# A change to a kernel

A Trainium2 kernel in raw Bass. Each change is traced through the code before it is run; then its result is given, and at the end why.

## The inputs

From the reference program:

~~~python
kernel_name = 'mk_dlrm_tower_d1_rec_r8_270b8a'
~~~

The reference program's inputs, by name, type and shape:

~~~text
dense_ctx: float32 [2048, 16]
ids: int32 [2048, 27]
tbl_0: float32 [12500, 128]
tbl_1: float32 [1250, 128]
tbl_2: float32 [1250, 128]
tbl_3: float32 [125000, 128]
tbl_4: float32 [1250, 128]
tbl_5: float32 [1000, 128]
tbl_6: float32 [12500, 128]
tbl_7: float32 [1250, 128]
tbl_8: float32 [1250, 128]
tbl_9: float32 [12500, 128]
tbl_10: float32 [1250, 128]
tbl_11: float32 [1000, 128]
tbl_12: float32 [12500, 128]
tbl_13: float32 [12500, 128]
tbl_14: float32 [1250, 128]
tbl_15: float32 [1000, 128]
tbl_16: float32 [12500, 128]
tbl_17: float32 [1000, 128]
tbl_18: float32 [1000, 128]
tbl_19: float32 [12500, 128]
tbl_20: float32 [1250, 128]
tbl_21: float32 [12500, 128]
tbl_22: float32 [1250, 128]
tbl_23: float32 [1250, 128]
tbl_24: float32 [1000, 128]
tbl_25: float32 [1000, 128]
tbl_26: float32 [1000, 128]
W_top1: float32 [367, 512]
b_top1: float32 [512]
W_top2: float32 [512, 256]
b_top2: float32 [256]
W_top3: float32 [256, 1]
~~~

## The kernel

This version passes the check below.

~~~python
import numpy as np
SAMPLES, DIM, FEATURES, DENSE = 2048, 128, 27, 16
TILE, TILES_PER_SLAB = 128, 4
SLAB = TILE * TILES_PER_SLAB
SLABS = SAMPLES // SLAB
GROUPS, GROUP = 4, 32
HALF = GROUP // 2
PICKED_ROWS = {5: 1000, 11: 1000, 15: 1000, 17: 1000, 18: 1000, 24: 1000, 25: 1000, 26: 1000}
PICKED = list(PICKED_ROWS)
GATHERED = [f for f in range(FEATURES) if f not in PICKED]
NP, NG = len(PICKED), len(GATHERED)
ORDER = GATHERED + PICKED
CHUNK = 125
CHUNKS = [PICKED_ROWS[f] // CHUNK for f in PICKED]
FIRST = [sum(CHUNKS[:k]) for k in range(NP)]
ALL = sum(CHUNKS)
SHIFTS = (FEATURES - 1) // 2
WRAPPED = FEATURES + SHIFTS
PARTS = 3
ANCHORS = FEATURES // PARTS
PAIRS = ANCHORS * SHIFTS
DENSE_IN = [8, 8, 0]
PART_ROWS = [PAIRS + d for d in DENSE_IN]
H1, H2 = 512, 256
H1C, H2C = H1 // 128, H2 // 128
PER_BANK = 4
BANKFULS = [GATHERED[a:a + PER_BANK] for a in range(0, NG, PER_BANK)]
NB = len(BANKFULS)
RING = 7
RAW = 2
RAW_SIZE = max(CHUNKS) * DIM
LAST_PIECES = [(0, 2), (2, 3), (3, 4)]
MLP = H1C + H2C + 1
TRIPS = [(s, 0, TILES_PER_SLAB) for s in range(SLABS - 1)] + [(SLABS - 1, a, b) for a, b in LAST_PIECES]
WHOLE = SLABS - 1
TURN, PICK, DOTS, LAYER = range(4)
def turn(tile, *banks):
    return [(TURN, tile, j) for j in banks]
def pick_of(*features):
    return [(PICK, 0, k) for k in features]
def dots_of(tile, *halves):
    return [(DOTS, tile, h) for h in halves]
def layer_of(*results, piece=None):
    return [(LAYER, piece, m) for m in results]
BANKS = range(NB)
BEFORE = -1
FIRST_STEPS = (turn(1, 0, 1) + dots_of(0, 0, 1) + turn(1, 2, 3, 4) + pick_of(0) + dots_of(1, 0, 1) + pick_of(1)
               + turn(2, *BANKS) + pick_of(2) + dots_of(2, 0) + pick_of(3) + dots_of(2, 1) + pick_of(4)
               + turn(3, *BANKS) + pick_of(5, 6) + dots_of(3, 0) + pick_of(7) + dots_of(3, 1))
STEPS = (turn(0, 0, 1) + pick_of(0) + turn(0, 2, 3, 4) + pick_of(1) + dots_of(0, 0, 1) + layer_of(0)
         + turn(1, 0, 1) + layer_of(1) + turn(1, 2, 3, 4) + pick_of(2) + dots_of(1, 0) + pick_of(3) + dots_of(1, 1)
         + turn(2, 0, 1) + layer_of(2) + turn(2, 2, 3, 4) + pick_of(4) + dots_of(2, 0) + layer_of(3) + pick_of(5)
         + dots_of(2, 1)
         + turn(3, 0, 1) + layer_of(4) + turn(3, 2, 3, 4) + pick_of(6) + dots_of(3, 0) + pick_of(7) + dots_of(3, 1)
         + layer_of(5, 6))
LAST_STEPS = (turn(0, *BANKS) + dots_of(0, 0, 1) + layer_of(0, 1)
              + turn(1, 0, 1) + layer_of(2) + turn(1, 2, 3, 4) + layer_of(3) + dots_of(1, 0) + layer_of(4)
              + dots_of(1, 1) + layer_of(5, 6)
              + turn(2, *BANKS) + dots_of(2, 0, 1) + layer_of(0, 1, 2, 3, 4, 5, piece=0)
              + turn(3, *BANKS) + layer_of(6, piece=0) + dots_of(3, 0, 1) + layer_of(*range(MLP), piece=1)
              + layer_of(*range(MLP), piece=2))
EARLY = 2
def first_layer_rows():
    rows = []
    dense = FEATURES * (FEATURES - 1) // 2
    for part in range(PARTS):
        for i in range(part * ANCHORS, (part + 1) * ANCHORS):
            for k in range(1, SHIFTS + 1):
                a, b = sorted((ORDER[i], ORDER[(i + k) % FEATURES]))
                rows.append(b * (b - 1) // 2 + a)
        rows += range(dense, dense + DENSE_IN[part])
        dense += DENSE_IN[part]
    return rows
def dense_by_trip(dense):
    tiles = dense.reshape(SLABS, TILES_PER_SLAB, GROUPS, GROUP, DENSE)
    return np.concatenate([tiles[s, a:b].transpose(3, 1, 0, 2).reshape(DENSE, -1) for s, a, b in TRIPS], axis=1)
def constants():
    ident = np.eye(128, dtype=np.float32)
    row_of = np.concatenate([n * np.arange(CHUNK)[:, None] + np.arange(n)[None, :] for n in CHUNKS], axis=1)
    spread = np.repeat(np.eye(NP, dtype=np.float32)[:, :, None], CHUNK, axis=2).reshape(NP, NP * CHUNK)
    return ident, row_of.astype(np.float32), np.ascontiguousarray(spread)
def build(nc, ids, picked_ids, tables, denseT, w1, b1, w2, b2, w3, ident_in, row_of_in, spread_in, out):
    from contextlib import ExitStack
    import concourse.bass as bass
    from concourse import mybir
    from concourse.alu_op_type import AluOpType as ALU
    F32, F16, F32R, I32, U32 = mybir.dt.float32, mybir.dt.float16, mybir.dt.float32r, mybir.dt.int32, mybir.dt.uint32
    ACT = mybir.ActivationFunctionType
    grams = nc.dram_tensor("grams", [FEATURES, WRAPPED, SLAB], F32, kind="Internal").ap()
    last_grams = [nc.dram_tensor(f"last_grams{i}", [FEATURES, WRAPPED, (b - a) * TILE], F32, kind="Internal").ap()
                  for i, (a, b) in enumerate(LAST_PIECES)]
    Q = SLAB // GROUPS
    ctx = ExitStack()
    with ctx:
        def sb(name, shape, dt=F32):
            return ctx.enter_context(nc.sbuf_tensor(name, shape, dt))
        def pb(name):
            return ctx.enter_context(nc.psum_tensor(name, [128, 512], F32))
        def sem(name):
            return ctx.enter_context(nc.semaphore(name))
        ident = sb("ident", [128, 128])
        row_of = sb("row_of", [CHUNK, ALL])
        spread = sb("spread", [NP, NP * CHUNK], F16)
        pids = sb("pids", [NP, SAMPLES], F16)
        index = sb("index", [128, TILES_PER_SLAB, FEATURES], I32)
        rows = sb("rows", [128, 2, NG, DIM])
        hi = sb("hi", [CHUNK, ALL * DIM], F32R)
        lo = sb("lo", [CHUNK, ALL * DIM], F32R)
        onehot = sb("onehot", [CHUNK, RING, SLAB], F32R)
        pickedT = sb("pickedT", [128, 2, NP, SLAB])
        eT = sb("eT", [128, TILE, FEATURES])
        z = sb("z", [128, FEATURES, Q])
        raw = z[:, :, :].rearrange("p j q -> p (j q)")
        zT = sb("zT", [max(PART_ROWS), PARTS, SLAB])
        w1s = sb("w1s", [max(PART_ROWS), PARTS, H1])
        w2s = sb("w2s", [128, H1C, H2])
        w3s = sb("w3s", [128, H2C])
        b1s = sb("b1s", [128, H1C])
        b2s = sb("b2s", [128, H2C])
        h1 = sb("h1", [128, H1C, SLAB])
        h2 = sb("h2", [128, H2C, SLAB])
        ys = sb("ys", [1, SLAB])
        spread_raw = zT[0:NP, :, :].rearrange("p a b -> p (a b)")[:, 0:NP * CHUNK]
        near = h2[0:CHUNK, :, :]
        pids_raw = h1[0:NP, :, :].rearrange("p a b -> p (a b)").bitcast(I32)
        turned = [pb(f"turned{k}") for k in range(2)]
        idb = [pb(f"idb{k}") for k in range(2)]
        pick = pb("pick")
        dots = [pb(f"dots{k}") for k in range(2)]
        layer = pb("layer")
        first_banks = [pick, layer]
        index_loaded = [sem(f"index_loaded{t}") for t in range(TILES_PER_SLAB)]
        gathered = [sem(f"gathered{k}") for k in range(2)]
        ident_loaded = sem("ident_loaded")
        small_loaded = sem("small_loaded")
        weights_loaded = sem("weights_loaded")
        raw_loaded = [sem(f"raw_loaded{k}") for k in range(RAW)]
        hi_split, lo_split = sem("hi_split"), sem("lo_split")
        ids_ready, ids_near, dots_cleared = sem("ids_ready"), sem("ids_near"), sem("dots_cleared")
        turned_filled, turned_copied = sem("turned_filled"), sem("turned_copied")
        vector_turned_copied = sem("vector_turned_copied")
        idb_filled = sem("idb_filled")
        onehot_ready, onehot_used = sem("onehot_ready"), sem("onehot_used")
        pick_copied, picked_placed = sem("pick_copied"), sem("picked_placed")
        dots_filled, dots_copied = sem("dots_filled"), sem("dots_copied")
        grams_stored, zT_loaded = sem("grams_stored"), sem("zT_loaded")
        layer_filled, layer_copied = sem("layer_filled"), sem("layer_copied")
        y_stored, table_in = sem("y_stored"), sem("table_in")
        waited = sem("waited")
        def raw_of(k):
            return raw[0:CHUNK, (k % RAW) * RAW_SIZE:(k % RAW) * RAW_SIZE + CHUNKS[k] * DIM]
        def table_of(k):
            return slice(FIRST[k] * DIM, (FIRST[k] + CHUNKS[k]) * DIM)
        def layer_place(trip, m):
            if not isinstance(trip, int) or trip < WHOLE:
                return layer, slice(0, SLAB)
            _, t0, t1 = TRIPS[trip]
            return [layer, pick, idb[0], idb[1]][(MLP * (trip - WHOLE) + m) % 4], slice(t0 * TILE, t1 * TILE)
        def shared(t, j):
            m = NB * t + j + 1
            return NB * TILES_PER_SLAB * WHOLE + (m + 1) // 2, m // 2
        def used_before(i):
            return i - RING if i >= RING else max(j for j in range(ALL) if j % RING == i) - ALL
        GRAM_STORES, ZT_LOADS = 2 * GROUPS, PARTS + 2
        block = ctx.enter_context(nc.Block())
        @block.gpsimd
        def _(pool):
            def slab(s, first):
                for t in range(TILES_PER_SLAB):
                    n = s * TILES_PER_SLAB + t
                    pool.wait_ge(index_loaded[t], 16 * (s + 1))
                    if not (first and t < 2):
                        pool.wait_ge(turned_filled, NB * (n - 1))
                    pool.sem_inc(waited, 1)
                    for a, f in enumerate(GATHERED):
                        pool.indirect_dma_start(
                            rows[:, t % 2, a, :], None, tables[f],
                            bass.IndirectOffsetOnAxis(ap=index[:, t, f:f + 1].bitcast(U32), axis=0),
                        ).then_inc(gathered[t % 2], 16)
            slab(0, True)
            with pool.Fori(1, SLABS) as s:
                slab(s, False)
        @block.sync
        def _(sp):
            by_tile = ids.rearrange("(n p) f -> p n f", p=TILE)
            tables_by_row = [tables[f].rearrange("(p c) d -> p (c d)", c=c) for f, c in zip(PICKED, CHUNKS)]
            for t in range(TILES_PER_SLAB):
                sp.dma_start(index[:, t, :], by_tile[:, t, :]).then_inc(index_loaded[t], 16)
                if t < RAW:
                    sp.dma_start(raw_of(t), tables_by_row[t]).then_inc(raw_loaded[t], 16)
            for k in range(RAW, NP):
                sp.wait_ge(hi_split, k - RAW + 1)
                sp.wait_ge(lo_split, k - RAW + 1)
                sp.dma_start(raw_of(k), tables_by_row[k]).then_inc(raw_loaded[k % RAW], 16)
            at = 0
            for part, r in enumerate(PART_ROWS):
                sp.dma_start(w1s[0:r, part, :], w1[at:at + r, :]).then_inc(weights_loaded, 16)
                at += r
            sp.dma_start(w2s[:, :, :], w2.rearrange("(c p) n -> p c n", p=128)).then_inc(weights_loaded, 16)
            sp.dma_start(w3s[:, :], w3).then_inc(weights_loaded, 16)
            sp.dma_start(b1s[:, :], b1).then_inc(weights_loaded, 16)
            sp.dma_start(b2s[:, :], b2).then_inc(weights_loaded, 16)
            def next_indices(s):
                for t in range(TILES_PER_SLAB):
                    sp.wait_ge(gathered[t % 2], 16 * NG * (2 * s + t // 2 + 1))
                    sp.sem_inc(waited, 1)
                    sp.dma_start(index[:, t, :], by_tile[:, bass.ds((s + 1) * TILES_PER_SLAB + t, 1), :]
                                 .rearrange("p n f -> p (n f)")).then_inc(index_loaded[t], 16)
            def pairs_to_partitions(trip, first):
                whole = not isinstance(trip, int) or trip < WHOLE
                s, t0, t1 = (trip, 0, TILES_PER_SLAB) if whole else TRIPS[trip]
                sp.wait_ge(dots_copied, 2 * (TILES_PER_SLAB * s + t1))
                sp.sem_inc(waited, 1)
                if not first:
                    sp.wait_ge(zT_loaded, 16 * ZT_LOADS * trip)
                to = grams if whole else last_grams[trip - WHOLE]
                n = (t1 - t0) * TILE
                each = n // GROUPS
                for g in range(GROUPS):
                    for at, width in ((0, FEATURES), (FEATURES, SHIFTS)):
                        sp.dma_start(to[:, at:at + width, g * each:(g + 1) * each],
                                     z[g * 32:g * 32 + FEATURES, 0:width, t0 * GROUP:t1 * GROUP])\
                          .then_inc(grams_stored, 16)
                if not first:
                    sp.wait_ge(layer_filled, MLP * ((trip if whole else WHOLE) - 1) + H1C)
                    sp.sem_inc(waited, 1)
                at = 0
                cols = slice(t0 * TILE, t1 * TILE)
                for part, d in enumerate(DENSE_IN):
                    if d:
                        sp.dma_start(zT[PAIRS:PAIRS + d, part, cols], denseT[at:at + d, bass.ds(s * SLAB + t0 * TILE, n)])\
                          .then_inc(zT_loaded, 16)
                        at += d
                sp.wait_ge(grams_stored, 16 * GRAM_STORES * (trip + 1))
                for part in range(PARTS):
                    i = part * ANCHORS
                    src = bass.AP(to.tensor, (i * WRAPPED + i + 1) * n, [[(WRAPPED + 1) * n, ANCHORS], [n, SHIFTS], [1, n]])
                    sp.dma_start(zT[0:PAIRS, part, cols], src).then_inc(zT_loaded, 16)
            def store_y(trip):
                whole = not isinstance(trip, int) or trip < WHOLE
                s, t0, t1 = (trip, 0, TILES_PER_SLAB) if whole else TRIPS[trip]
                sp.wait_ge(layer_copied, MLP * (trip + 1))
                sp.sem_inc(waited, 1)
                dst = out[bass.ds(s * SLAB + t0 * TILE, (t1 - t0) * TILE), :]
                sp.dma_start(dst.rearrange("(t g q) o -> o g t q", g=GROUPS, q=GROUP),
                             ys[:, t0 * TILE:t1 * TILE].rearrange("o (g t q) -> o g t q", g=GROUPS, q=GROUP))\
                  .then_inc(y_stored, 16)
            next_indices(0)
            pairs_to_partitions(0, True)
            with sp.Fori(1, SLABS - 1) as s:
                next_indices(s)
                pairs_to_partitions(s, False)
                store_y(s - 1)
            pairs_to_partitions(WHOLE, False)
            store_y(WHOLE - 1)
            for trip in range(WHOLE + 1, len(TRIPS)):
                pairs_to_partitions(trip, False)
                store_y(trip - 1)
            store_y(len(TRIPS) - 1)
            sp.wait_ge(y_stored, 16 * len(TRIPS))
        @block.scalar
        def _(act):
            for dst, src in ((row_of[:, :], row_of_in), (spread_raw, spread_in), (pids_raw, picked_ids)):
                act.dma_start(dst, src).then_inc(small_loaded, 16)
            act.dma_start(ident[:, :], ident_in).then_inc(ident_loaded, 16)
            act.wait_ge(dots_cleared, 1)
            nc.scalar.copy(ys[:, 0:1], dots[0][0:1, 0:1]).then_inc(table_in, 1)
            def copy_turned(s, t, j, first):
                n = s * TILES_PER_SLAB + t
                if j < 2 and not (first and t == 0):
                    act.wait_ge(dots_filled, 2 * n)
                act.wait_ge(turned_filled, NB * n + j + 1)
                a, fs = j * PER_BANK, len(BANKFULS[j])
                nc.scalar.copy(eT[:, :, a:a + fs].rearrange("p b f -> p f b"),
                               turned[(NB * t + j) % 2][:, 0:fs * TILE].rearrange("p (f b) -> p f b", f=fs))\
                  .then_inc(turned_copied, 1)
            def place_picked(s, t):
                act.wait_ge(pick_copied, NP * (s + 1))
                nc.scalar.copy(eT[:, :, NG:FEATURES].rearrange("p b f -> p f b"),
                               pickedT[:, bass.ds(s % 2, 1), :, t * TILE:(t + 1) * TILE]
                               .rearrange("p o f b -> p (o f) b")).then_inc(picked_placed, 1)
            def copy_pick(s, k, bank):
                act.wait_ge(onehot_used, ALL * s + FIRST[k] + CHUNKS[k])
                nc.scalar.copy(pickedT[:, bass.ds(s % 2, 1), k, :].rearrange("p o b -> p (o b)"), bank[:, :])\
                  .then_inc(pick_copied, 1)
            def copy_layer(trip, m):
                act.wait_ge(layer_filled, MLP * trip + m + 1)
                bank, cols = layer_place(trip, m)
                src = bank[:, 0:cols.stop - cols.start]
                if m < H1C:
                    op = nc.scalar.activation(h1[:, m, cols], src, ACT.Relu, bias=b1s[:, m:m + 1])
                elif m < H1C + H2C:
                    op = nc.scalar.activation(h2[:, m - H1C, cols], src, ACT.Relu, bias=b2s[:, m - H1C:m - H1C + 1])
                else:
                    if not isinstance(trip, int) or trip > 0:
                        act.wait_ge(y_stored, 16 * (trip if not isinstance(trip, int) or trip < WHOLE else WHOLE))
                    op = nc.scalar.copy(ys[:, cols], src[0:1, :])
                op.then_inc(layer_copied, 1)
            def copy_dots(s, t, h, first):
                if t == 0 and h == 0 and not first:
                    act.wait_ge(grams_stored, 16 * GRAM_STORES * s)
                act.wait_ge(dots_filled, 2 * (s * TILES_PER_SLAB + t) + h + 1)
                q = t % TILES_PER_SLAB * GROUP + h * HALF
                nc.scalar.copy(z[:, :, q:q + HALF].rearrange("p j q -> p q j"),
                               dots[h][:, 0:HALF * FEATURES].rearrange("p (q j) -> p q j", q=HALF))\
                  .then_inc(dots_copied, 1)
            def slab(s, steps, first, last=False):
                for kind, at, x in steps:
                    if kind == TURN and last:
                        if (NB * at + x) % 2 == 0:
                            copy_turned(s, at, x, first)
                    elif kind == TURN:
                        copy_turned(s, at, x, first)
                        if x == 0:
                            place_picked(s, at)
                    elif kind == PICK:
                        copy_pick(s + 1, x, pick)
                    elif kind == DOTS:
                        copy_dots(s, at, x, first)
                    elif at is None:
                        copy_layer(s - 1, x)
                    else:
                        copy_layer(WHOLE + at, x)
            def copy_ids(k):
                act.wait_ge(idb_filled, k + 1)
                if k >= 2:
                    act.wait_ge(onehot_ready, FIRST[k - 1])
                nc.scalar.copy(near[:, k % 2, :], idb[k % 2][0:CHUNK, :]).then_inc(ids_near, 1)
            def split_high(k):
                act.wait_ge(raw_loaded[k % RAW], 16 * (k // RAW + 1))
                nc.scalar.copy(hi[:, table_of(k)], raw_of(k)).then_inc(hi_split, 1)
            split_high(0)
            copy_ids(0)
            split_high(1)
            copy_ids(1)
            for k in range(NP):
                copy_pick(0, k, first_banks[k % 2])
                if k == EARLY:
                    for j in BANKS:
                        copy_turned(0, 0, j, True)
                if k + 2 < NP:
                    copy_ids(k + 2)
                    split_high(k + 2)
            place_picked(0, 0)
            act.wait_ge(weights_loaded, 16 * (PARTS + 4))
            slab(0, FIRST_STEPS, True)
            with act.Fori(1, SLABS - 1) as s:
                slab(s, STEPS, False)
            slab(SLABS - 1, LAST_STEPS, False, last=True)
        @block.vector
        def _(dve):
            for d in dots:
                nc.vector.memset(d[:, :], 0.0).then_inc(dots_cleared, 1)
            dve.wait_ge(small_loaded, 48)
            nc.vector.tensor_copy(spread[:, :], spread_raw).then_inc(ids_ready, 1)
            nc.vector.tensor_copy(pids[:, :], pids_raw).then_inc(ids_ready, 1)
            def one_hots(s, k, first):
                if first:
                    dve.wait_ge(ids_near, k + 1)
                    spread_out = near[:, k % 2, :]
                else:
                    dve.wait_ge(idb_filled, NP * s + k + 1)
                    spread_out = idb[k % 2][0:CHUNK, :]
                for i in range(FIRST[k], FIRST[k] + CHUNKS[k]):
                    if not (first and i < RING):
                        dve.wait_ge(onehot_used, ALL * s + used_before(i) + 1)
                    nc.vector.tensor_scalar(onehot[:, i % RING, :], spread_out, row_of[:, i:i + 1], None,
                                            ALU.is_equal).then_inc(onehot_ready, 1)
            for k in range(NP):
                dve.wait_ge(hi_split, k + 1)
                nc.vector.tensor_tensor(lo[:, table_of(k)], raw_of(k), hi[:, table_of(k)].bitcast(F32),
                                        ALU.subtract).then_inc(lo_split, 1)
                one_hots(0, k, True)
            with dve.Fori(1, SLABS) as s:
                for k in range(NP):
                    one_hots(s, k, False)
            for t in range(TILES_PER_SLAB):
                dve.wait_ge(dots_filled, 2 * (TILES_PER_SLAB * WHOLE + t))
                if t == 0:
                    dve.wait_ge(pick_copied, NP * SLABS)
                nc.vector.tensor_copy(eT[:, :, NG:FEATURES].rearrange("p b f -> p f b"),
                                      pickedT[:, WHOLE % 2, :, t * TILE:(t + 1) * TILE]).then_inc(picked_placed, 1)
                for j in BANKS:
                    if (NB * t + j) % 2 == 1:
                        dve.wait_ge(turned_filled, NB * (TILES_PER_SLAB * WHOLE + t) + j + 1)
                        a, fs = j * PER_BANK, len(BANKFULS[j])
                        nc.vector.tensor_copy(eT[:, :, a:a + fs].rearrange("p b f -> p f b"),
                                              turned[1][:, 0:fs * TILE].rearrange("p (f b) -> p f b", f=fs))\
                          .then_inc(vector_turned_copied, 1)
        @block.tensor
        def _(pe):
            def turn_rows(s, t, j, first, last=False):
                n = s * TILES_PER_SLAB + t
                if j == 0:
                    pe.wait_ge(gathered[t % 2], 16 * NG * (2 * s + t // 2 + 1))
                if last and NB * t + j >= 2:
                    by_scalar, by_vector = shared(t, j - 2)
                    if (NB * t + j) % 2 == 0:
                        pe.wait_ge(turned_copied, by_scalar)
                    else:
                        pe.wait_ge(vector_turned_copied, by_vector)
                elif not (first and t == 0 and j < 2):
                    pe.wait_ge(turned_copied, NB * n + j - 1)
                for c in range(len(BANKFULS[j])):
                    op = nc.tensor.transpose(turned[(NB * t + j) % 2][:, c * TILE:(c + 1) * TILE],
                                             rows[:, t % 2, j * PER_BANK + c, :], ident[:, :])
                op.then_inc(turned_filled, 1)
            def spread_ids(s, k, first):
                if not (first and k < 2):
                    pe.wait_ge(onehot_ready, ALL * s + (FIRST[k - 1] if k >= 2 else 0))
                    pe.sem_inc(waited, 1)
                nc.tensor.matmul(idb[k % 2][0:CHUNK, :], spread[:, k * CHUNK:(k + 1) * CHUNK],
                                 pids[:, bass.ds(s * SLAB, SLAB)], start=True, stop=True).then_inc(idb_filled, 1)
            def pick_feature(s, k, bank, first):
                if k + 1 < NP:
                    spread_ids(s, k + 1, first)
                if not first or k >= 2:
                    pe.wait_ge(pick_copied, k - 1 if first else NP * s + k)
                if first:
                    pe.wait_ge(lo_split, k + 1)
                for c in range(CHUNKS[k]):
                    i = FIRST[k] + c
                    pe.wait_ge(onehot_ready, ALL * s + i + 1)
                    part = slice(i * DIM, (i + 1) * DIM)
                    nc.tensor.matmul(bank[:, :], hi[:, part], onehot[:, i % RING, :], start=c == 0, stop=False)
                    nc.tensor.matmul(bank[:, :], lo[:, part], onehot[:, i % RING, :], start=False,
                                     stop=c == CHUNKS[k] - 1).then_inc(onehot_used, 1)
            def dot_products(s, t, h, first, last=False):
                n = s * TILES_PER_SLAB + t
                if h == 0:
                    if last:
                        by_scalar, by_vector = shared(t, NB - 1)
                        pe.wait_ge(turned_copied, by_scalar)
                        pe.wait_ge(vector_turned_copied, by_vector)
                    else:
                        pe.wait_ge(turned_copied, NB * (n + 1))
                    pe.wait_ge(picked_placed, n + 1)
                if first and t == 0:
                    pe.wait_ge(dots_cleared, h + 1)
                else:
                    pe.wait_ge(dots_copied, 2 * n + h - 1)
                for q in range(HALF):
                    for g in range(GROUPS):
                        b = g * GROUP + h * HALF + q
                        op = nc.tensor.matmul(dots[h][g * 32:g * 32 + FEATURES, q * FEATURES:(q + 1) * FEATURES],
                                              eT[:, b, :], eT[:, b, :], start=True, stop=True, tile_position=(0, 32 * g))
                op.then_inc(dots_filled, 1)
            def dense_layer(trip, m):
                if m == 0:
                    pe.wait_ge(zT_loaded, 16 * ZT_LOADS * (trip + 1))
                bank, cols = layer_place(trip, m)
                if not isinstance(trip, int) or trip < WHOLE:
                    if not (isinstance(trip, int) and trip == 0 and m == 0):
                        pe.wait_ge(layer_copied, MLP * trip + m)
                else:
                    bank_free = max(MLP * trip + m - 3, MLP * WHOLE)
                    layer_read = MLP * trip + (0 if m < H1C else H1C if m < H1C + H2C else H1C + H2C)
                    pe.wait_ge(layer_copied, max(bank_free, layer_read))
                if m < H1C:
                    terms = [(w1s[0:r, p, m * 128:(m + 1) * 128], zT[0:r, p, cols]) for p, r in enumerate(PART_ROWS)]
                elif m < H1C + H2C:
                    a = (m - H1C) * 128
                    terms = [(w2s[:, c, a:a + 128], h1[:, c, cols]) for c in range(H1C)]
                else:
                    terms = [(w3s[:, c:c + 1], h2[:, c, cols]) for c in range(H2C)]
                to = bank[0:128 if m < MLP - 1 else 1, 0:cols.stop - cols.start]
                for i, (w, x) in enumerate(terms):
                    op = nc.tensor.matmul(to, w, x, start=i == 0, stop=i == len(terms) - 1)
                op.then_inc(layer_filled, 1)
            def slab(s, steps, first, last=False):
                if any(kind == PICK for kind, _, _ in steps):
                    spread_ids(s + 1, 0, False)
                for kind, at, x in steps:
                    if kind == TURN:
                        turn_rows(s, at, x, first, last)
                    elif kind == PICK:
                        pick_feature(s + 1, x, pick, False)
                    elif kind == DOTS:
                        dot_products(s, at, x, first, last)
                    elif at is None:
                        dense_layer(s - 1, x)
                    else:
                        dense_layer(WHOLE + at, x)
            pe.wait_ge(ids_ready, 2)
            spread_ids(0, 0, True)
            for k in range(NP):
                pick_feature(0, k, first_banks[k % 2], True)
                if k == EARLY:
                    pe.wait_ge(ident_loaded, 16)
                    for j in BANKS:
                        turn_rows(0, 0, j, True)
            pe.wait_ge(weights_loaded, 16 * (PARTS + 4))
            slab(0, FIRST_STEPS, True)
            with pe.Fori(1, SLABS - 1) as s:
                slab(s, STEPS, False)
            pe.wait_ge(pick_copied, NP * SLABS)
            slab(SLABS - 1, LAST_STEPS, False, last=True)
def kernel(**inputs):
    import concourse.bacc as bacc
    from concourse import mybir
    from concourse.bass_utils import run_bass_kernel_spmd
    nc = bacc.Bacc("TRN2", target_bir_lowering=False, num_devices=1)
    ids = np.ascontiguousarray(inputs["ids"])
    w1 = np.asarray(inputs["W_top1"])
    ident, row_of, spread = constants()
    arrays = {
        "ids": ids,
        "picked_ids": np.ascontiguousarray(ids.T[PICKED]),
        "denseT": dense_by_trip(np.asarray(inputs["dense_ctx"])),
        "w1": np.ascontiguousarray(w1[first_layer_rows()]),
        "b1": np.ascontiguousarray(np.asarray(inputs["b_top1"]).reshape(H1C, 128).T),
        "w2": np.ascontiguousarray(inputs["W_top2"]),
        "b2": np.ascontiguousarray(np.asarray(inputs["b_top2"]).reshape(H2C, 128).T),
        "w3": np.ascontiguousarray(np.asarray(inputs["W_top3"]).reshape(H2C, 128).T),
        "ident_in": ident, "row_of_in": row_of, "spread_in": spread,
    }
    arrays |= {f"tbl_{f}": np.ascontiguousarray(inputs[f"tbl_{f}"]) for f in range(FEATURES)}
    aps = {n: nc.dram_tensor(f"in_{n}", a.shape, mybir.dt.from_np(a.dtype), kind="ExternalInput").ap()
           for n, a in arrays.items()}
    tables = [aps.pop(f"tbl_{f}") for f in range(FEATURES)]
    out = nc.dram_tensor("out_y", [SAMPLES, 1], mybir.dt.float32, kind="ExternalOutput").ap()
    build(nc, tables=tables, out=out, **aps)
    result = run_bass_kernel_spmd(nc, [{f"in_{n}": a for n, a in arrays.items()}], core_ids=[0])
    return result.results[0]["out_y"]
~~~

## The check

Each version is built for the chip and then run in the instruction-level simulator with its race detector on. The run must end, and the outputs must be finite and agree with the reference within bounds. A version can fail by a data race, a semaphore race, a deadlock, NaN or inf, wrong values, a read of memory that it has not written, or a refusal by the build. The simulator fills memory that was never written with NaN and refuses most reads of bytes that still belong to an earlier tile. The race detector takes semaphore waits and drains, with what follows from them, as order. Queue order serves between TensorE's matmuls and transposes, except in the row-tile case below; on another engine it does not order a compute instruction's write after an earlier compute instruction's read, whatever the distance. It also counts as data races, when nothing orders them, two engines on one PSUM bank and 32-partition quadrant, reads included; two matmuls from different row tiles of one tiling mode into one bank and quadrant; and two Pool instructions in which different Q7 cores both read or both write the same 16 partitions, the cores being counted from each operand's start partition. A wait on an engine's compute instruction covers its earlier compute instructions. Most reads of SBUF or PSUM bytes last written under another tensor's name are refused, padding included.

## Change 1, to the kernel above

~~~diff
--- before.py
+++ after.py
@@ -109,7 +109,7 @@
         onehot = sb("onehot", [CHUNK, RING, SLAB], F32R)
         pickedT = sb("pickedT", [128, 2, NP, SLAB])
         eT = sb("eT", [128, TILE, FEATURES])
-        z = sb("z", [128, FEATURES, Q])
+        z = sb("z", [128, WRAPPED, Q])
         raw = z[:, :, :].rearrange("p j q -> p (j q)")
         zT = sb("zT", [max(PART_ROWS), PARTS, SLAB])
         w1s = sb("w1s", [max(PART_ROWS), PARTS, H1])
@@ -142,7 +142,7 @@
         idb_filled = sem("idb_filled")
         onehot_ready, onehot_used = sem("onehot_ready"), sem("onehot_used")
         pick_copied, picked_placed = sem("pick_copied"), sem("picked_placed")
-        dots_filled, dots_copied = sem("dots_filled"), sem("dots_copied")
+        dots_filled, dots_copied, dots_wrapped = sem("dots_filled"), sem("dots_copied"), sem("dots_wrapped")
         grams_stored, zT_loaded = sem("grams_stored"), sem("zT_loaded")
         layer_filled, layer_copied = sem("layer_filled"), sem("layer_copied")
         y_stored, table_in = sem("y_stored"), sem("table_in")
@@ -156,12 +156,15 @@
                 return layer, slice(0, SLAB)
             _, t0, t1 = TRIPS[trip]
             return [layer, pick, idb[0], idb[1]][(MLP * (trip - WHOLE) + m) % 4], slice(t0 * TILE, t1 * TILE)
+        def repeated(t, h):
+            q = t * GROUP + h * HALF
+            return z[:, FEATURES:WRAPPED, q:q + HALF], z[:, 0:SHIFTS, q:q + HALF]
         def shared(t, j):
             m = NB * t + j + 1
             return NB * TILES_PER_SLAB * WHOLE + (m + 1) // 2, m // 2
         def used_before(i):
             return i - RING if i >= RING else max(j for j in range(ALL) if j % RING == i) - ALL
-        GRAM_STORES, ZT_LOADS = 2 * GROUPS, PARTS + 2
+        GRAM_STORES, ZT_LOADS = GROUPS, PARTS + 2
         block = ctx.enter_context(nc.Block())
         @block.gpsimd
         def _(pool):
@@ -210,6 +213,7 @@
                 whole = not isinstance(trip, int) or trip < WHOLE
                 s, t0, t1 = (trip, 0, TILES_PER_SLAB) if whole else TRIPS[trip]
                 sp.wait_ge(dots_copied, 2 * (TILES_PER_SLAB * s + t1))
+                sp.wait_ge(dots_wrapped, 2 * (TILES_PER_SLAB * s + t1))
                 sp.sem_inc(waited, 1)
                 if not first:
                     sp.wait_ge(zT_loaded, 16 * ZT_LOADS * trip)
@@ -217,10 +221,8 @@
                 n = (t1 - t0) * TILE
                 each = n // GROUPS
                 for g in range(GROUPS):
-                    for at, width in ((0, FEATURES), (FEATURES, SHIFTS)):
-                        sp.dma_start(to[:, at:at + width, g * each:(g + 1) * each],
-                                     z[g * 32:g * 32 + FEATURES, 0:width, t0 * GROUP:t1 * GROUP])\
-                          .then_inc(grams_stored, 16)
+                    sp.dma_start(to[:, :, g * each:(g + 1) * each], z[g * 32:g * 32 + FEATURES, :, t0 * GROUP:t1 * GROUP])\
+                      .then_inc(grams_stored, 16)
                 if not first:
                     sp.wait_ge(layer_filled, MLP * ((trip if whole else WHOLE) - 1) + H1C)
                     sp.sem_inc(waited, 1)
@@ -296,14 +298,17 @@
                         act.wait_ge(y_stored, 16 * (trip if not isinstance(trip, int) or trip < WHOLE else WHOLE))
                     op = nc.scalar.copy(ys[:, cols], src[0:1, :])
                 op.then_inc(layer_copied, 1)
-            def copy_dots(s, t, h, first):
+            def copy_dots(s, t, h, first, last):
                 if t == 0 and h == 0 and not first:
                     act.wait_ge(grams_stored, 16 * GRAM_STORES * s)
                 act.wait_ge(dots_filled, 2 * (s * TILES_PER_SLAB + t) + h + 1)
                 q = t % TILES_PER_SLAB * GROUP + h * HALF
-                nc.scalar.copy(z[:, :, q:q + HALF].rearrange("p j q -> p q j"),
+                nc.scalar.copy(z[:, 0:FEATURES, q:q + HALF].rearrange("p j q -> p q j"),
                                dots[h][:, 0:HALF * FEATURES].rearrange("p (q j) -> p q j", q=HALF))\
                   .then_inc(dots_copied, 1)
+                if not last:
+                    act.wait_ge(dots_copied, 2 * (s * TILES_PER_SLAB + t) + h + 1)
+                    nc.scalar.copy(*repeated(t, h)).then_inc(dots_wrapped, 1)
             def slab(s, steps, first, last=False):
                 for kind, at, x in steps:
                     if kind == TURN and last:
@@ -316,7 +321,7 @@
                     elif kind == PICK:
                         copy_pick(s + 1, x, pick)
                     elif kind == DOTS:
-                        copy_dots(s, at, x, first)
+                        copy_dots(s, at, x, first, last)
                     elif at is None:
                         copy_layer(s - 1, x)
                     else:
@@ -387,6 +392,9 @@
                         nc.vector.tensor_copy(eT[:, :, a:a + fs].rearrange("p b f -> p f b"),
                                               turned[1][:, 0:fs * TILE].rearrange("p (f b) -> p f b", f=fs))\
                           .then_inc(vector_turned_copied, 1)
+                for h in range(2):
+                    dve.wait_ge(dots_copied, 2 * (TILES_PER_SLAB * WHOLE + t) + h + 1)
+                    nc.vector.tensor_copy(*repeated(t, h)).then_inc(dots_wrapped, 1)
         @block.tensor
         def _(pe):
             def turn_rows(s, t, j, first, last=False):
~~~

### Trace

1. The diff, hunk by hunk.
- `z` grows from `[128, 27, 128]` to `[128, 40, 128]` fp32; `raw` is its flat view.
- New semaphore `dots_wrapped`.
- New `repeated(t, h)`: destination `z[:, 27:40, q:q+16]`, source `z[:, 0:13, q:q+16]`.
- `GRAM_STORES` goes from 8 to 4 (`grams_stored` counts).
- SP waits on `dots_wrapped` in `pairs_to_partitions`.
- One gram store per group, `z[g*32:g*32+27, :, ...]`, replaces two.
- `copy_dots` writes `z[:, 0:27, ...]`, then, unless `last`, waits on `dots_copied` and copies `repeated` on ScalarE.
- `last` is passed through.
- VectorE copies `repeated` for the last slab.

2. Does SBUF still fit? `z` grows by 13·128·4 = 6656 bytes per partition. With NG = 19, ALL = 64, bytes per partition: `ident` 512, `row_of` 256, `spread` 2000, `pids` 4096, `index` 432, `rows` 19456, `hi` 32768, `lo` 32768, `onehot` 14336, `pickedT` 32768, `eT` 13824, `z` 20480, `zT` 6144, `w1s` 6144, `w2s` 4096, `w3s` 8, `b1s` 16, `b2s` 8, `h1` 8192, `h2` 4096, `ys` 2048. Running sums: 7296 after `index`, 26752, 59520, 92288, 106624, 139392, 153216, 173696 after `z`, 179840, 185984, 190080, 190112, 198304, 202400, 204448. The Trainium skill, "SBUF — State Buffer", gives about 208 KiB usable after the descriptor scratch. The margin is about 8,400 bytes, well above padding for 21 tensors. It fits.

3. Does the `raw` staging meet the new writes? `raw_of(k)` covers flat elements 0..2047 (`RAW_SIZE` = 1024, two slots), that is `j` = 0..15 of `z`, as before since Q = 128 is unchanged. The wrap destination `j` = 27..39 is elements 3456..5119, which `raw` never touches. The wrap source `j` = 0..12 overlaps `raw`, but it is read only after `copy_dots` has overwritten those columns for the same `q`, which step 4 orders.

4. ScalarE read after its own write. The first copy writes `z[:, 0:27, q:q+16]` on all 128 partitions and increments `dots_copied`. Then `act.wait_ge(dots_copied, 2 * (s * TILES_PER_SLAB + t) + h + 1)`: s=0,t=0,h=0 gives 1; s=1,t=2,h=1 gives 14; s=2,t=3,h=1 gives 24. Only `copy_dots` increments `dots_copied`, once per call in order (t, h), so each value is exactly this copy's increment. The read is ordered, and every source byte is written under the name `z`. Partitions 27..31 of each group come from `dots`, zeroed by the memset, so they hold finite values. `q` agrees: `t % 4 * 32 + h * 16` equals `t * 32 + h * 16` for t < 4. Source and destination are disjoint, both fp32 SBUF from partition 0, legal for ScalarE.

5. ScalarE write after the previous slab's DMA read. The wrap write to `z[:, 27:40]` in slab s follows the gram stores of trip s−1, which read `j` = 0..39. `act.wait_ge(grams_stored, 16 * GRAM_STORES * s)` at t=0,h=0 gives 64 for s=1, 128 for s=2, 192 for s=3. Each trip now issues 4 DMAs of 16, so 64 per trip: the values cover all stores of trips below s. Can a later trip's increments fill the count? Trip s stores wait for `dots_copied` of slab s, which comes after this wait, and SP itself waited for the full count `64·(trip+1)` before moving on. No mixing.

6. ScalarE main copy after an earlier wrap read. In slab s+1 the main copy rewrites `z[:, 0:13, q]`, which the wrap copy of slab s read; same-engine order does not count. The chain: wrap copy → `dots_wrapped` → `sp.wait_ge(dots_wrapped, 8(s+1))` → gram DMAs → `grams_stored` → ScalarE's wait `64(s+1)` → main copy. The same chain orders the wrap write over the previous slab's wrap write. Within a slab each (t, h) has its own `q` range.

7. `dots_wrapped` counts. ScalarE increments 8 per slab for s = 0, 1, 2: 24. VectorE increments 8 in the last slab: 25..32. SP waits 8, 16, 24 for trips 0..2, and for `LAST_PIECES` 2·(12+2) = 28, 30, 32. Two engines increment it: can a VectorE increment help meet 24? VectorE's first wrap waits `dots_copied` ≥ 2·12+0+1 = 25. That increment comes from ScalarE's first main copy of slab 3, which stands after `grams_stored` ≥ 192, which follows trip 2's stores, which follow `sp.wait_ge(dots_wrapped, 24)`. So VectorE's increments all come after SP's wait for 24 has passed, and 24 is met only by ScalarE's. Values 28, 30, 32 are then VectorE's 4th, 6th and 8th increments, tiles 1, 2, 3 complete, matching `t1` = 2, 3, 4.

8. VectorE wrap accesses in the last slab. The read of `z[:, 0:13, q]` waits for 25..32 on `dots_copied`, the matching ScalarE copy. The write to `z[:, 27:40, q]` follows trip 2's DMA reads and slab 2's ScalarE wrap write through the chain of step 7. Trip 3's DMAs read `q` 0..63 while VectorE writes `q` 64..95 and ScalarE writes `j` < 27 of later `q`: different bytes. Source and destination rows are disjoint, so the split-port overlap hazard of `tensor_copy` does not arise. Neighbours on VectorE write `eT` from `turned[1]` and `pickedT`, no shared bytes with `z`.

9. Deadlock in the last slab? VectorE order per t: wait `dots_filled` 24+2t, place, odd turn copies, then wraps waiting `dots_copied` 25+2t, 26+2t. Odd banks: t=0 j=1,3; t=1 j=0,2,4; t=2 j=1,3; t=3 j=0,2,4. `dot_products(t)` needs VectorE's copies of tile t only, issued before the wraps. ScalarE's `copy_dots(t, 1)` must arrive without VectorE's tile t+1 work. t=0: ScalarE does even turns, then dots 0,1. t=1: between `dots_of(1, 0)` and `dots_of(1, 1)` stands `layer_of(4)` of trip 2, needing only layers on PE and `zT` of trip 2. t=2: turns then dots. t=3: `layer_of(6, piece=0)` precedes dots; piece 0 needs `zT_loaded` for trip 3, hence `dots_wrapped` 28, given by VectorE at tile 1. After tile 2's dots, PE's piece 0 layers need the same 28, already reachable. Piece 1 needs 30 and piece 2 needs 32, both after dots(3) on PE, which needs VectorE's tile-3 turns, after tile-2 wraps needing `dots_copied` 30, earned before piece 0's layers. SP before trip 4 waits `layer_filled` 18 and `store_y(2)` needs `layer_copied` 21, both reached earlier. No cycle.

10. Values and DMA shape. The old pair wrote `to[:, 0:27]` from `z` 0..26 and `to[:, 27:40]` from `z` 0..12. The new store writes `to[:, 0:40, g*each:(g+1)*each]` from `z[27 partitions, 40, (t1−t0)·32]`; `each` = 128, 64, 32, 32 matches. Since `z[:, 27+k] = z[:, k]` exactly in fp32, `grams` is identical. `sp.wait_ge(grams_stored, 64·(trip+1))` covers the four stores before the `zT` loads.

11. Weighing. Space fits, counts agree, values are unchanged, no cycle appears. The riskiest new access is VectorE's increment of `dots_wrapped` and write of `z[:, 27:40]` beside ScalarE's, closed by `act.wait_ge(grams_stored, 16 * GRAM_STORES * s)` at s=3 together with `dve.wait_ge(dots_copied, ...)`. The version should pass.

Verdict before the run: it passes the check (chance of passing: 88 in 100).

### Result

The version passed the check.

## Why change 1 passed

A near version failed with a data race:

~~~text
PsumBankConflict: PSUM bank conflict (core 0): Activation READ(dots0) and the earlier DVE READ(dots0) both use PSUM bank 5, partitions 0-31, and nothing orders them: the earlier instruction is DVE instruction #272 and engine Activation is only synchronized with DVE instructions through #271.
Prior Instruction I-1807 : DVE TensorCopy wait:S[dots_filled]>=25 out=[dt.float32@z_set+3456:[[5120, 128], [1, 16], [128, 13]]] in=[dt.float32@dots0_set:[[512, 128], [27, 16], [1, 13]]]  update:S[dots_wrapped]++1
[cut]
~~~

From that version to this one (the hunks that bear on the fault; one other is left out):

~~~diff
--- before.py
+++ after.py
@@ -157,8 +157,7 @@
             _, t0, t1 = TRIPS[trip]
             return [layer, pick, idb[0], idb[1]][(MLP * (trip - WHOLE) + m) % 4], slice(t0 * TILE, t1 * TILE)
-        def to_z(bank, t, h, columns, at):
+        def repeated(t, h):
             q = t * GROUP + h * HALF
-            return (z[:, at:at + columns, q:q + HALF].rearrange("p j q -> p q j"),
-                    bank[:, 0:HALF * FEATURES].rearrange("p (q j) -> p q j", q=HALF)[:, :, 0:columns])
+            return z[:, FEATURES:WRAPPED, q:q + HALF], z[:, 0:SHIFTS, q:q + HALF]
         def shared(t, j):
             m = NB * t + j + 1
@@ -304,7 +303,11 @@
                     act.wait_ge(grams_stored, 16 * GRAM_STORES * s)
                 act.wait_ge(dots_filled, 2 * (s * TILES_PER_SLAB + t) + h + 1)
-                nc.scalar.copy(*to_z(dots[h], t, h, FEATURES, 0)).then_inc(dots_copied, 1)
+                q = t % TILES_PER_SLAB * GROUP + h * HALF
+                nc.scalar.copy(z[:, 0:FEATURES, q:q + HALF].rearrange("p j q -> p q j"),
+                               dots[h][:, 0:HALF * FEATURES].rearrange("p (q j) -> p q j", q=HALF))\
+                  .then_inc(dots_copied, 1)
                 if not last:
-                    nc.scalar.copy(*to_z(dots[h], t, h, SHIFTS, FEATURES)).then_inc(dots_wrapped, 1)
+                    act.wait_ge(dots_copied, 2 * (s * TILES_PER_SLAB + t) + h + 1)
+                    nc.scalar.copy(*repeated(t, h)).then_inc(dots_wrapped, 1)
             def slab(s, steps, first, last=False):
                 for kind, at, x in steps:
@@ -390,9 +393,7 @@
                                               turned[1][:, 0:fs * TILE].rearrange("p (f b) -> p f b", f=fs))\
                           .then_inc(vector_turned_copied, 1)
-                if t == 0:
-                    dve.wait_ge(grams_stored, 16 * GRAM_STORES * WHOLE)
                 for h in range(2):
-                    dve.wait_ge(dots_filled, 2 * (TILES_PER_SLAB * WHOLE + t) + h + 1)
-                    nc.vector.tensor_copy(*to_z(dots[h], t, h, SHIFTS, FEATURES)).then_inc(dots_wrapped, 1)
+                    dve.wait_ge(dots_copied, 2 * (TILES_PER_SLAB * WHOLE + t) + h + 1)
+                    nc.vector.tensor_copy(*repeated(t, h)).then_inc(dots_wrapped, 1)
         @block.tensor
         def _(pe):
~~~

The weak point was the VectorE copy that fills `z[:, FEATURES:WRAPPED, ...]` in the last slab. In the near version it read PSUM through `to_z(dots[h], t, h, SHIFTS, FEATURES)` after `dve.wait_ge(dots_filled, ...)`, while ScalarE's `copy_dots` read the same `dots[h]` after the same count, 2·12+0+1 = 25. The message shows it: I-1807 waits `S[dots_filled]>=25`, reads `dots0_set`, writes `z_set+3456` (27·128) and increments `dots_wrapped`. The other party is an Activation read of `dots0`, likely `copy_dots` at t=0, h=0, since its instruction is cut. The rule is in the check and in the Trainium skill, "PSUM — Partial Sum Buffer": two engines on one bank and quadrant collide even when both read, and readers can get wrong data. Message and page agree.

Here `repeated` takes its source from SBUF, `z[:, 0:SHIFTS, q:q + HALF]`, so ScalarE alone reads `dots[h]`. `dve.wait_ge(dots_copied, 2 * (TILES_PER_SLAB * WHOLE + t) + h + 1)` orders VectorE's read after ScalarE's write. It also replaces the dropped `grams_stored` wait: increment 25 follows `act.wait_ge(grams_stored, 16 * GRAM_STORES * s)`, 192 at s=3. With no second reader of `dots[h]`, TensorE needs no wait on `dots_wrapped`. The chip was not run.

The trace in hindsight. The forecast was right; Steps 7 and 8 decided it: VectorE's wrap waits for `dots_copied` 25..32, behind `grams_stored` 192, and step 1 recorded the source as `z[:, 0:13, q:q+16]`, in SBUF. The trace did not remark that this source keeps VectorE off the `dots` banks, the hazard of the near version. The total 204448 recounts. Step 2's limit rested on an approximate figure and a guess at padding; the build settles the fit. The run also settles, in the simulator, that two engines incrementing `dots_wrapped` meet the race check.

To carry over. When a copy out of a PSUM bank is duplicated or shared with a second engine, check whether both engines touch the same bank and quadrant after the same wait, since two reads collide too. A second copy taken from the SBUF result must be ordered after the first copy by a wait or a drain, or by what follows from them; here it is a wait on the first copy's increment.
